# A change to a kernel

A Trainium2 kernel in raw Bass. Each change is traced through the code before it is run; then its result is given, and at the end why.

## The inputs

From the reference program:

~~~python
kernel_name = 'mk_adaln_d4_jaxref_r8_5d3a4a'
~~~

The reference program's inputs, by name, type and shape:

~~~text
L0_attn_x: float32 [1, 1024, 256]
L0_attn_Wq: float32 [1024, 256]
L0_attn_Wkv: float32 [2048, 256]
L0_attn_q_scale: float32 [128]
L0_attn_k_scale: float32 [128]
L0_attn_Wg: float32 [8, 256]
L0_attn_bg: float32 [8]
L0_attn_Wo: float32 [256, 1024]
L0_ffn_W_q: float32 [256, 128]
L0_ffn_keys: float32 [2, 64, 64]
L0_ffn_down_embed: float32 [512, 256]
L0_ffn_up_embed: float32 [512, 256]
L0_ffn_gate_w: float32 [256, 1024]
L0_ffn_up_w: float32 [256, 1024]
L0_ffn_down_w: float32 [1024, 256]
L0_c: float32 [1, 256]
L0_wmod: float32 [256, 1536]
L1_attn_Wq: float32 [256, 256]
L1_attn_bq: float32 [256]
L1_attn_Wk: float32 [256, 256]
L1_attn_bk: float32 [256]
L1_attn_Wv: float32 [256, 256]
L1_attn_bv: float32 [256]
L1_attn_Wbeta: float32 [256, 2]
L1_attn_bbeta: float32 [2]
L1_attn_Walpha: float32 [256, 2]
L1_attn_balpha: float32 [2]
L1_ffn_gate_weight: float32 [64, 256]
L1_ffn_gate_up_proj: float32 [64, 192, 256]
L1_ffn_down_proj: float32 [64, 256, 96]
L1_ffn_similarity: float32 [64, 64]
L1_c: float32 [1, 256]
L1_wmod: float32 [256, 1536]
L2_attn_Wq: float32 [256, 256]
L2_attn_Wk: float32 [256, 256]
L2_attn_Wv: float32 [256, 256]
L2_attn_Wo: float32 [256, 256]
L2_attn_conv_w: float32 [256, 1, 4]
L2_attn_conv_b: float32 [256]
L2_attn_Wig: float32 [256, 256]
L2_attn_big: float32 [256]
L2_attn_Wog: float32 [256, 256]
L2_attn_bog: float32 [256]
L2_attn_Wg: float32 [256, 16]
L2_attn_bg: float32 [16]
L2_attn_vnw: float32 [16]
L2_attn_vnb: float32 [16]
L2_attn_mnw: float32 [16]
L2_attn_mnb: float32 [16]
L2_attn_gnw: float32 [256]
L2_attn_gnb: float32 [256]
L2_attn_ln1w: float32 [256]
L2_attn_ln1b: float32 [256]
L2_attn_ln2w: float32 [256]
L2_attn_ln2b: float32 [256]
L2_attn_Wgate: float32 [256, 1024]
L2_attn_Wval: float32 [256, 1024]
L2_attn_Wout: float32 [1024, 256]
L2_ffn_gate_weight: float32 [8, 256]
L2_ffn_gate_w: float32 [8, 176, 256]
L2_ffn_up_w: float32 [8, 176, 256]
L2_ffn_down_w: float32 [8, 256, 176]
L2_ffn_sh_gate_w: float32 [352, 256]
L2_ffn_sh_up_w: float32 [352, 256]
L2_ffn_sh_down_w: float32 [256, 352]
L2_c: float32 [1, 256]
L2_wmod: float32 [256, 1536]
L3_attn_Wq: float32 [256, 2048]
L3_attn_Wk: float32 [256, 2048]
L3_attn_Wv: float32 [256, 2048]
L3_attn_Wo: float32 [2048, 256]
L3_attn_betas: float32 [1, 16, 1, 128]
L3_ffn_gate_w: float32 [8, 256]
L3_ffn_W: float32 [256, 256]
L3_ffn_atoms: float32 [64, 2048]
L3_ffn_expert_atom_weights: float32 [8, 64]
L3_ffn_importance: float32 [8, 2048]
L3_ffn_mask_idx: int32 [2048]
L3_c: float32 [1, 256]
L3_wmod: float32 [256, 1536]
~~~

## The kernel

This version passes the check below. Parts that the changes do not touch are left out, as marked.

~~~python
from contextlib import ExitStack, contextmanager
import numpy as np
import concourse.bass as bass
import concourse.mybir as mybir
F32 = mybir.dt.float32
F32R = mybir.dt.float32r
I32 = mybir.dt.int32
ACT = mybir.ActivationFunctionType
ALU = mybir.AluOpType
AX = mybir.AxisListType
P = 128
T = 1024
D = 256
DB = D // P
CH = 512
NCH = T // CH
TT = T // P
# ... lines 18 to 23 left out
    def link(self, eng, ins):
        ins.then_inc(self.sem, 1)
        self.k += 1
        if self.turn is None:
            self.done, self.k = self.done + 1, 0
            eng.wait_ge(self.sem, self.done)
        else:
            eng.wait_ge(self.sem, self.turn * self.each + (self.done + self.k))
# ... lines 32 to 36 left out
class Core:
    def __init__(self, nc, ctx, dram):
# ... lines 39 to 44 left out
        self.zeros = ctx.enter_context(nc.sbuf_tensor("zeros", [P, CH], F32))
        self.mean_w = ctx.enter_context(nc.sbuf_tensor("mean_w", [P, P], F32))
        self.eps = ctx.enter_context(nc.sbuf_tensor("eps", [P, 4], F32))
        self.bank = ctx.enter_context(nc.psum_tensor("bank", [P, 8, CH], F32))
        self.dve_chain = Chain(self.sem("dve_step"))
        self.act_chain = Chain(self.sem("act_step"))
        self.pool_chain = Chain(self.sem("pool_step"))
        self.calls = {}
    def sem(self, name):
        if self.local is None:
            return self.ctx.enter_context(self.nc.semaphore(name))
# ... lines 56 to 64 left out
    def idle_products(self, pe, count, bank=7):
# ... lines 66 to 76 left out
def chunk(c):
    return slice(c * CH, (c + 1) * CH)
def tile(t):
    return slice(t * P, (t + 1) * P)
# ... lines 81 to 97 left out
class Modulations:
# ... lines 99 to 113 left out
    def on_scalar(self, act, layers):
        for n in layers:
            act.wait_ge(self.w_in[n], 16)
            for b in range(DB):
                act.activation(self.w[n][:, b], self.w[n][:, b], ACT.Identity,
# ... lines 119 to 131 left out
    def finish(self, dve, layers, bank):
        k, step, first, count = self.k, self.k.dve_chain, layers[0], len(layers)
# ... lines 134 to 137 left out
        dve.sem_inc(self.copied, 1)
        for at in (SCALE_A, SCALE_B):
            s = mod[:, :, at:at + DB]
            step.link(dve, dve.tensor_scalar(s, s, 1.0, None, ALU.add))
        for at in (GATE_A, GATE_B):
# ... lines 143 to 173 left out
class LayerNorm:
    PIECES = 4
    W = T // PIECES
    def __init__(self, k, ctx, src, dst, scale, shift):
        self.k, self.src, self.dst, self.scale, self.shift = k, src, dst, scale, shift
        self.at = self.PIECES * k.calls.setdefault("layernorms", 0)
# ... lines 180 to 183 left out
        self.rs = ctx.enter_context(k.nc.sbuf_tensor(f"ln_rstd{self.at}", [P, T], F32))
    def piece(self, p):
        return slice(p * self.W, (p + 1) * self.W)
    def wait(self, eng, c=NCH - 1):
        for b in range(DB):
            eng.wait_ge(self.s[f"out_b{b}"], self.at + (c + 1) * self.PIECES // NCH)
    def on_tensor(self, pe):
        k, s = self.k, self.s
        for p in range(self.PIECES):
            for b in range(DB):
                last = pe.matmul(k.bank[:, p, 0:self.W], k.mean_w[:], self.src[:, b, self.piece(p)], start=(b == 0),
                                 stop=(b == DB - 1))
            last.then_inc(s["mean_ready"], 1)
        for p in range(self.PIECES):
            pe.wait_ge(s["squared"], self.at + p + 1)
            for b in range(DB):
                last = pe.matmul(k.bank[:, p, self.W:2 * self.W], k.mean_w[:], self.sq[:, b, self.piece(p)],
# ... lines 201 to 203 left out
    def on_vector(self, dve):
        k, s, dst = self.k, self.s, self.dst
        for p in range(self.PIECES):
            dve.wait_ge(s["mean_ready"], self.at + p + 1)
            dve.tensor_tensor(dst[:, :, self.piece(p)], self.src[:, :, self.piece(p)],
                              over(k.bank[:, p, 0:self.W], DB), ALU.subtract).then_inc(s["centered"], 1)
# ... lines 210 to 213 left out
        for p in range(self.PIECES):
            dve.wait_ge(s["root_ready"], self.at + p + 1)
            for b in (1, 0):
                dve.scalar_tensor_tensor(dst[:, b, self.piece(p)], dst[:, b, self.piece(p)], self.scale[:, b:b + 1],
                                         self.rs[:, self.piece(p)], ALU.mult, ALU.mult
# ... lines 219 to 222 left out
    def on_scalar(self, act):
        k, s, rs = self.k, self.s, self.rs
# ... lines 225 to 229 left out
        def shift_second(p):
            act.wait_ge(s["scaled_b1"], self.at + p + 1)
            act.activation(self.dst[:, 1, self.piece(p)], self.dst[:, 1, self.piece(p)], ACT.Identity,
                           bias=self.shift[:, 1:2]).then_inc(s["out_b1"], 1)
        for p in range(self.PIECES):
            act.wait_ge(s["var_ready"], self.at + p + 1)
            k.act_chain.link(act, act.activation(rs[:, self.piece(p)], k.bank[:, p, self.W:2 * self.W], ACT.Ln,
                                                 bias=k.eps[:, 0:1]))
            act.activation(rs[:, self.piece(p)], rs[:, self.piece(p)], ACT.Exp, scale=-0.5
# ... lines 239 to 258 left out
def gated_units(k, name, weights, units, gate, src=None, rows=None, turn=1, rows_per_turn=0, owner=None,
# ... lines 260 to 262 left out
    norm = route.norm if route else norm
    pairs = units // 2
    weighted = rows is not None
# ... lines 266 to 278 left out
    with ExitStack() as ctx:
        def sb(n, shape, dt=F32):
            return ctx.enter_context(nc.sbuf_tensor(f"{name}_{n}", shape, dt))
# ... lines 282 to 284 left out
        s = sb("s", [P, NCH, CH])
        a = sb("a", [P, NCH, CH])
        a_hi, a_lo = (sb("a_" + n, [P, NCH, CH], F32R) for n in ("hi", "lo"))
# ... lines 288 to 290 left out
        with nc.Block() as block:
            @block.sync
            def _(sp):
                def load_rows(dst, ready, g, j):
                    for p0, p1, r in owner(j):
                        sp.dma_start(dst[p0:p1], rows[bass.ds(g * rows_per_turn + r, 1)].to_broadcast(
# ... lines 297 to 329 left out
            def _(pool):
                def low_parts(u, half, out):
                    pool.wait_ge(in_hi_ready, u + 1)
                    pool.tensor_tensor(wi_lo[:, half], w[:, half, w_in_part], wi_hi[:, half].bitcast(F32),
                                       ALU.subtract).then_inc(in_split, 1)
                    pool.wait_ge(out_hi_ready, u + 1)
                    pool.tensor_tensor(wo_lo[:, out], w[:, half, w_out_part], wo_hi[:, out].bitcast(F32),
                                       ALU.subtract).then_inc(out_split, 1)
                if weighted:
                    route.on_pool(pool)
                for u in range(kept):
                    low_parts(u, u % 2, 2 + u)
                with pool.Fori(first_pair, pairs) as i:
                    for half in range(2):
                        low_parts(i * 2 + half, half, half)
            @block.tensor
            def _(pe):
# ... lines 347 to 353 left out
                def up(at, n, begin=False):
# ... lines 355 to 357 left out
                    if begin:
# ... lines 359 to 407 left out
            def _(act):
                def high_in(at, unit):
                    half = unit % 2
                    act.wait_ge(loaded[half], at * 32 + (32 + 32 * (unit // 2)))
                    act.activation(wi_hi[:, half], w[:, half, w_in_part], ACT.Identity).then_inc(in_hi_ready, 1)
                def high_out(at, unit, out):
                    half = unit % 2
                    act.wait_ge(loaded[half], at * 32 + (32 + 32 * (unit // 2)))
                    act.activation(wo_hi[:, out], w[:, half, w_out_part], ACT.Identity).then_inc(out_hi_ready, 1)
# ... lines 417 to 420 left out
                def high_act(at, n, values, first=False):
# ... lines 422 to 424 left out
                    act.activation(a_hi[:, n % 2, :], values, ACT.Identity).then_inc(hi_ready, 1)
# ... lines 426 to 434 left out
                if weighted:
                    route.on_scalar(act, -1)
                    for c in range(NCH):
                        norm.wait(act, c)
                        act.activation(src_hi[:, :, chunk(c)], src[:, :, chunk(c)], ACT.Identity
# ... lines 440 to 455 left out
                else:
# ... lines 457 to 459 left out
                    for c in range(NCH):
                        if norm:
                            norm.wait(act, c)
                        act.activation(src_hi[:, :, chunk(c)], src[:, :, chunk(c)], ACT.Identity
# ... lines 464 to 470 left out
            def _(dve):
# ... lines 472 to 491 left out
                def pair(i, first):
                    for n in range(4):
# ... lines 494 to 500 left out
                        else:
                            dve.sem_inc(gated, 1)
# ... lines 503 to 537 left out
def owners(f, count=2):
    def pieces(j):
        out, at = [], j * P
        while at < (j + 1) * P:
            end = min((at // f + 1) * f, (j + 1) * P)
            out.append((at - j * P, end - j * P, at // f))
            at = end
        if len(out) == 1:
            out = [(0, P // 2, out[0][2]), (P // 2, P, out[0][2])]
        assert len(out) == count
        return out
    return pieces
def l0_attention(k, norm):
    nc, d = k.nc, k.dram
# ... lines 552 to 564 stand in the diff
        def sb(n, shape, dt=F32):
            return ctx.enter_context(nc.sbuf_tensor("l0_" + n, shape, dt))
        wv = sb("wv", [P, DB, H * P])
        wv_hi, wv_lo = (sb("wv_" + n, [P, DB, H * P], F32R) for n in ("hi", "lo"))
        h_hi, h_lo = (sb("h_" + n, [P, DB, T], F32R) for n in ("hi", "lo"))
        w = sb("w", [P, 2, DB, 2 * P])
        w_hi, w_lo = (sb("w_" + n, [P, 2, DB, 2 * P], F32R) for n in ("hi", "lo"))
        wo = sb("wo", [P, H, D])
        wg = sb("wg", [P, DB, H])
# ... lines 574 to 579 stand in the diff
        rn = sb("rn", [P, 4, CH])
        mask = sb("mask", [P, TT, P])
# ... lines 582 to 588 stand in the diff
            def _(sp):
                sp.dma_start(w[:, 0], d["l0_wqk"][0].rearrange("(b p) n -> p b n", p=P)).then_inc(w_in[0], 16)
                sp.dma_start(wv[:], d["l0_wv"].rearrange("(b p) n -> p b n", p=P)).then_inc(s["v_w_in"], 16)
                sp.dma_start(wg[:], d["l0_wg"].rearrange("(b p) n -> p b n", p=P)).then_inc(s["v_w_in"], 16)
# ... lines 593 to 595 left out
                sp.dma_start(wo[:], d["l0_wo"].rearrange("(h p) n -> p h n", p=P)).then_inc(s["wo_in"], 16)
                for h in range(2, H):
                    sp.wait_ge(s["w_split"], h - 1)
# ... lines 599 to 601 left out
            def _(pool):
                step = k.pool_chain
                def low_parts(h):
                    pool.wait_ge(s["w_hi_ready"], h + 1)
                    pool.tensor_tensor(w_lo[:, h % 2], w[:, h % 2], w_hi[:, h % 2].bitcast(F32), ALU.subtract
                                       ).then_inc(s["w_split"], 1)
                step.link(pool, pool.memset(qk[:, :, 0:W], 0.0))
                step.link(pool, pool.memset(mask[:, TT - 1], 0.0))
                for rows, cols, sign in ((EVEN, EVEN, 1), (EVEN, ODD, -1), (ODD, EVEN, -1), (ODD, ODD, 1)):
                    part = mask[rows, TT - 1, cols]
                    step.link(pool, pool.affine_select(out=part, in_=part, compare_op=ALU.is_ge, fill=NEG, base=0,
                                                       pattern=[[-sign, W]], channel_multiplier=sign))
                step.link(pool, pool.tensor_copy(mask[:, 0:TT - 1], over(mask[:, TT - 1], TT - 1)))
                step.link(pool, pool.memset(mask[EVEN, 0, ODD], NEG))
                pool.sem_inc(s["mask_ready"], 1)
# ... lines 617 to 623 stand in the diff
                norm.on_tensor(pe)
                pe.wait_ge(s["v_w_in"], 48)
                for t in range(TT):
                    if t % (TT // NCH) == 0:
# ... lines 628 to 632 left out
                def project(n, h):
                    pe.wait_ge(s["w_split"], h + 1)
                    if h:
                        pe.wait_ge(s[side[n] + "_normed"], 2 * h)
                    for c in range(NCH):
                        if h == 0 and n == 0:
                            pe.wait_ge(s["h_split"], c + 1)
# ... lines 640 to 645 left out
                def values(t):
                    for n in range(2):
                        j = 2 * t + n
                        if j >= 2:
                            pe.wait_ge(s["v_copied"], j - 1)
# ... lines 651 to 656 left out
                def square_sums(n, h, banks):
                    for c in range(NCH):
                        pe.wait_ge(s[side[n] + "_squared"], 2 * h + c + 1)
                        pe.matmul(k.bank[:, banks[c], :], k.ones[:], sq[:, 2 * n + c, :], start=True, stop=True
                                  ).then_inc(s[side[n] + "_summed"], 1)
                def scores(h):
# ... lines 663 to 669 stand in the diff
                            width = cols.stop - cols.start
                            last = pe.matmul(out[rows, cols], qk[:, 0, at + rows.start:at + rows.stop],
# ... lines 672 to 693 stand in the diff
                    for t in range(4 * part, 4 * part + 4):
                        last = pe.transpose(k.bank[:, TURN[part], tile(t % 4)], sc[:, t, :], k.ident[:])
# ... lines 696 to 704 stand in the diff
                project(0, 0)
                project(1, 0)
                pe.wait_ge(s["wv_split"], 1)
                values(0)
                pe.wait_ge(s["gate_one"], 1)
                square_sums(0, 0, SUMS[0:2])
# ... lines 711 to 713 left out
                square_sums(1, 0, SUMS[0:2])
# ... lines 715 to 717 left out
                pe.wait_ge(s["v_copied"], 2 * TT)
                for h in range(H):
                    scores(h)
                    if h + 1 < H:
# ... lines 722 to 725 left out
                        square_sums(0, h + 1, SUMS[0:2])
                        pe.wait_ge(s["scores_read"], 2 * h + 2)
                        square_sums(1, h + 1, SUMS[2:4])
                    for c in range(NCH):
# ... lines 730 to 733 left out
                        else:
                            pe.wait_ge(s["pt_second_copied"], h)
                        if h:
                            mix_values(h - 1, c, MIX[c])
# ... lines 738 to 750 stand in the diff
                pe.wait_ge(s["wo_in"], 16)
                for m in range(DB):
                    project_out((H - 2,), m)
                for m in range(DB):
# ... lines 755 to 757 left out
            def _(act):
                step = k.act_chain
                def high_parts(h):
# ... lines 761 to 763 left out
                    act.activation(w_hi[:, h % 2], w[:, h % 2], ACT.Identity).then_inc(s["w_hi_ready"], 1)
                def values_copy(j):
                    act.wait_ge(s["v_ready"], j + 1)
                    act.activation(v[:, j // 2, chunk(j % 2)], k.bank[:, j % 2, :], ACT.Identity
                                   ).then_inc(s["v_copied"], 1)
# ... lines 769 to 775 left out
                    step.link(act, act.activation(both, both, ACT.Ln, scale=65536.0))
                    act.activation(both, both, ACT.Exp, scale=-0.5).then_inc(s[side[n] + "_root"], 1)
                def exponentials(h, part):
                    act.wait_ge(s["best_ready"], 2 * h + part + 1)
# ... lines 780 to 789 stand in the diff
                norm.on_scalar(act)
                act.preload_act_table_set(EXP_LN)
                for c in range(NCH):
                    norm.wait(act, c)
                    act.activation(h_hi[:, :, chunk(c)], k.h[:, :, chunk(c)], ACT.Identity
                                   ).then_inc(s["h_hi_ready"], 1)
# ... lines 796 to 814 left out
                for h in range(H):
# ... lines 816 to 818 left out
                    if h + 1 < H:
                        for c in range(NCH):
                            square(1, h + 1, c)
                    exponentials(h, 1)
# ... lines 823 to 833 stand in the diff
                    if h + 2 < H:
# ... lines 835 to 841 stand in the diff
                step = k.dve_chain
                for c in range(NCH):
                    dve.wait_ge(s["h_hi_ready"], c + 1)
                    dve.tensor_tensor(h_lo[:, :, chunk(c)], k.h[:, :, chunk(c)], h_hi[:, :, chunk(c)].bitcast(F32),
                                      ALU.subtract).then_inc(s["h_split"], 1)
# ... lines 847 to 858 left out
                def clamp(n, h, banks):
                    for c in range(NCH):
                        dve.wait_ge(s[side[n] + "_summed"], 2 * h + c + 1)
                        dve.tensor_scalar(rn[:, 2 * n + c, :], k.bank[:, banks[c], :], 1.0e-24, None, ALU.max
                                          ).then_inc(s[side[n] + "_clamped"], 1)
                def normalise(n, h):
                    dve.wait_ge(s[side[n] + "_root"], h + 1)
                    for c in range(NCH):
                        dve.scalar_tensor_tensor(qk[:, n, W + c * CH:W + (c + 1) * CH], k.bank[:, 4 + 2 * n + c, :],
                                                 scales[:, n:n + 1], rn[:, 2 * n + c, :], ALU.mult, ALU.mult
                                                 ).then_inc(s[side[n] + "_normed"], 1)
                def read_scores(h, part):
                    four = slice(4 * part, 4 * part + 4)
                    dve.wait_ge(s["scores_ready"], 2 * h + part + 1)
                    dve.tensor_tensor(sc[:, four], k.bank[:, SCORES[part], :].rearrange("p (t q) -> p t q", q=P),
# ... lines 874 to 878 left out
                def weigh(h, part):
                    four = slice(4 * part, 4 * part + 4)
                    dve.wait_ge(s["probs_exp"], TT * h + 4 * part + 4)
                    step.link(dve, dve.reciprocal(st[:, 3, four], st[:, 1, four]))
# ... lines 883 to 892 stand in the diff
                normalise(1, 0)
                for h in range(H):
                    for part in range(2):
                        read_scores(h, part)
                    if h + 1 < H:
                        clamp(0, h + 1, SUMS[0:2])
# ... lines 899 to 918 stand in the diff
                    last = dve.scalar_tensor_tensor(k.x[:, m, chunk(c)], k.bank[:, 4 + j, :],
                                                    k.mod[:, 0, GATE_A + m:GATE_A + m + 1], k.x[:, m, chunk(c)],
                                                    ALU.mult, ALU.add)
                last.then_inc(s["y_done"], 1)
def l0_ffn(k, norm, mods):
# ... lines 924 to 933 left out
    with ExitStack() as outer:
# ... lines 935 to 937 left out
        with ExitStack() as ctx:
            def sb(n, shape):
                return ctx.enter_context(nc.sbuf_tensor("l0f_" + n, shape, F32))
# ... lines 941 to 955 left out
            with nc.Block() as block:
# ... lines 957 to 1004 left out
                def _(act):
# ... lines 1006 to 1008 left out
                    act.activation(r[:].rearrange("p t g e -> p (t g e)"),
                                   k.bank[:, 2:4, :].rearrange("p b n -> p (b n)"), ACT.Identity
# ... lines 1011 to 1033 left out
                def _(dve):
# ... lines 1035 to 1069 left out
                    for t in range(TT):
# ... lines 1071 to 1076 left out
                        wv = w[:, t % 2, :]
                        step.link(dve, dve.scalar_tensor_tensor(wv, f[:, t % 2].rearrange("p i j -> p (i j)"),
                                                                best[:, t, TOP - 1:TOP], fe[:, t % 2, :],
                                                                ALU.is_ge, ALU.mult))
                        step.link(dve, dve.tensor_reduce(st[:, 3, t:t + 1], wv[:, 0:E - 1], AX.X, ALU.add))
                        dve.tensor_scalar(wv[:, E - 1:E], st[:, 3, t:t + 1], -1.0, 1.0, ALU.mult, ALU.add
# ... lines 1083 to 1091 left out
def l1_attention(k, norm):
    nc, d = k.nc, k.dram
    H = 2
    names = ("w_in", "z_ready", "z_abs_ready", "z_exp", "one_plus_ready", "z_ln", "gates_ready", "alpha_ready",
             "alpha_ln", "cla_ready", "qkv_ready", "qkv_biased", "k_squared", "k_sum_ready", "k_rn_ready", "k_normed",
             "la_tri_ready", "row_ready", "row_exp", "dt_ready", "dt_exp", "decay_ready", "to_end_ready", "to_end_exp",
             "kw_ready", "qk_turned", "qt_copied", "qg_ready", "st_ready", "attn_ready", "y_ready", "delta_ready",
             "state_ready", "x_added", "const_ready")
    s = {n: k.sem("l1_" + n) for n in names}
    with ExitStack() as ctx:
        def sb(n, shape):
            return ctx.enter_context(nc.sbuf_tensor("l1_" + n, shape, F32))
# ... lines 1104 to 1124 left out
        at = sb("at", [P, TT, H, P])
# ... lines 1126 to 1128 left out
        def banks(first):
# ... lines 1130 to 1132 left out
        with nc.Block() as block:
# ... lines 1134 to 1160 left out
            def _(pe):
# ... lines 1162 to 1220 left out
                for c in range(NCH):
# ... lines 1222 to 1230 left out
                    last.then_inc(s["y_ready"], 1)
                k.idle_products(pe, 1, 0)
            @block.scalar
            def _(act):
# ... lines 1235 to 1247 left out
                act.sem_inc(s["k_squared"], 1)
# ... lines 1249 to 1259 left out
                for t in range(TT):
                    act.wait_ge(s["qk_turned"], t + 1)
                    act.activation(qkt[:, t].rearrange("p a h q -> p (a h q)"), k.bank[:, t % 4, :], ACT.Identity
                                   ).then_inc(s["qt_copied"], 1)
            @block.vector
            def _(dve):
# ... lines 1266 to 1299 left out
                dve.tensor_tensor(te[:].rearrange("p t h -> p (t h)"), banks(4)[:, :, P - 1],
# ... lines 1301 to 1305 left out
                step.link(dve, dve.tensor_tensor(all_of(dt), banks(4), each(cla[:]), ALU.subtract))
# ... lines 1307 to 1325 left out
                dve.tensor_tensor(all_of(at), banks(4), all_of(dt), ALU.mult).then_inc(s["attn_ready"], 1)
                for c in range(NCH):
                    dve.wait_ge(s["y_ready"], c + 1)
# ... lines 1329 to 1333 left out
class SimilarRoute:
# ... lines 1335 to 1337 left out
    def __init__(self, k, ctx, norm):
        self.k, self.norm, E = k, norm, self.E
# ... lines 1340 to 1342 left out
        def sb(n, shape, dt=F32):
            return ctx.enter_context(k.nc.sbuf_tensor("l1f_" + n, shape, dt))
        self.rows = k.nc.dram_tensor("l1f_token_weights", (E, T), F32, kind="Internal").ap()
# ... lines 1346 to 1362 left out
    def on_sync(self, sp, part):
# ... lines 1364 to 1367 left out
        else:
            sp.wait_ge(s["eff_copied"], NCH)
            sp.dma_start(self.rows, self.eff[:]).then_inc(s["stored"], 16)
            sp.wait_ge(s["stored"], 16)
    def on_pool(self, pool):
        step, ready = self.k.pool_chain, self.s
# ... lines 1374 to 1377 left out
        step.link(pool, pool.affine_select(out=self.sim[m], in_=self.sim[m], compare_op=ALU.not_equal, fill=1.0, base=0,
                                           pattern=[[-1, self.E]], channel_multiplier=1))
        step.link(pool, pool.tensor_copy(self.mp[0:self.E], self.k.ident[0:self.E, 0:self.E]))
        pool.sem_inc(ready["sim_ready"], 1)
# ... lines 1382 to 1411 left out
    def on_scalar(self, act, at):
# ... lines 1413 to 1420 left out
        if at == 5:
            act.wait_ge(s["wt_ready"], 1)
            act.activation(self.wt[:], k.bank[:, self.WT:self.WT + 2, :].rearrange("p n q -> p (n q)"), ACT.Identity
                           ).then_inc(s["wt_copied"], 1)
        if at == 6:
            for c in range(NCH):
                act.wait_ge(s["eff_ready"], c + 1)
                act.activation(self.eff[:, chunk(c)], k.bank[0:E, self.EFF[c], :], ACT.Identity
# ... lines 1429 to 1431 left out
        step = k.dve_chain
# ... lines 1433 to 1483 left out
def l1_ffn(k, norm):
    d = k.dram
    with ExitStack() as ctx:
        weights = UnitWeights(k, ctx, "l1m", d["l1f_win"], d["l1f_wout"])
        route = SimilarRoute(k, ctx, norm)
        gated_units(k, "l1m", weights, route.E * 96 // P, gate_col(k, 1, GATE_B), rows=route.rows, turn=6,
                    rows_per_turn=8, owner=owners(96), route=route)
class HeadNorm:
    TILES = [(b, c) for b in range(DB) for c in range(NCH)]
    def __init__(self, k, ctx, name, buf, group, eps, var_bank, mean_bank=None, like=None):
        self.k, self.buf, self.group, self.eps = k, buf, group, eps
        self.var_bank, self.mean_bank = var_bank, mean_bank
        self.sq, self.rs = (like.sq, like.rs) if like else (
            ctx.enter_context(k.nc.sbuf_tensor(f"{name}_{n}", [P, DB, T], F32)) for n in ("square", "root"))
        self.mean_ready, self.centered, self.squared, self.var_ready, self.root_ready = (
            k.sem(f"{name}_{n}") for n in ("mean_ready", "centered", "squared", "var_ready", "root_ready"))
    def tile(self, m, n):
        b, c = self.TILES[n]
        return m[:, b, chunk(c)]
# ... lines 1503 to 1517 left out
    def root(self, act, n):
        act.wait_ge(self.var_ready, n + 1)
        r = self.tile(self.rs, n)
# ... lines 1521 to 1523 left out
def l2_attention(k, norm):
# ... lines 1525 to 1527 left out
    names = ("cols_in", "w_in", "wo_in", "pad_ready", "conv_ready", "silu_ready", "proj_ready",
             "proj_copied", "scanned", "mixed", "gated", "y_ready", "x_added", "w_hi_ready",
             "w_split", "h_hi_ready", "h_split", "xc_hi_ready", "xc_split")
    s = {n: k.sem("l2_" + n) for n in names}
    with ExitStack() as outer:
# ... lines 1533 to 1539 left out
        with ExitStack() as ctx:
            def sb(n, shape):
                return ctx.enter_context(nc.sbuf_tensor("l2_" + n, shape, F32))
            w = sb("w", [P, DB, PROJ * D])
            wo = sb("wo", [P, DB, D])
# ... lines 1545 to 1549 left out
            with nc.Block() as block:
                @block.sync
                def _(sp):
                    sp.dma_start(cols[:], d["l2_cols"]).then_inc(s["cols_in"], 16)
                    sp.dma_start(w[:], d["l2_w"].rearrange("(b p) n -> p b n", p=P)).then_inc(s["w_in"], 16)
                    sp.dma_start(wo[:], d["l2_wo"].rearrange("(b p) n -> p b n", p=P)).then_inc(s["wo_in"], 16)
# ... lines 1556 to 1578 left out
            with ExitStack() as inner:
                norm1 = LayerNorm(k, inner, k.h, hp[:, :, TAPS - 1:], col("ln1w"), col("ln1b"))
                with nc.Block() as block:
# ... lines 1582 to 1584 left out
                    def _(act):
                        act.wait_ge(s["w_in"], 16)
                        act.activation(w_hi[:], w[:], ACT.Identity).then_inc(s["w_hi_ready"], 1)
                        norm1.on_scalar(act)
                    @block.gpsimd
                    def _(pool):
                        pool.wait_ge(s["w_hi_ready"], 1)
                        pool.tensor_tensor(w_lo[:], w[:], w_hi[:].bitcast(F32), ALU.subtract
                                           ).then_inc(s["w_split"], 1)
            with nc.Block() as block:
                @block.tensor
                def _(pe):
                    pe.wait_ge(s["w_split"], 1)
                    for n in range(PROJ * 4):
# ... lines 1599 to 1606 left out
                        for q, (wq, xq, b) in enumerate(passes):
                            if n < NCH and q == 0:
                                pe.wait_ge(s["h_hi_ready"], n + 1)
                            if n < NCH and q == 2 * DB:
                                pe.wait_ge(s["h_split"], n + 1)
# ... lines 1612 to 1615 left out
                def _(dve):
                    step = k.dve_chain
                    for c in range(NCH):
                        dve.wait_ge(s["h_hi_ready"], c + 1)
                        dve.tensor_tensor(h_lo[:, :, chunk(c)], hp[:, :, TAPS - 1 + c * CH:TAPS - 1 + (c + 1) * CH],
                                          h_hi[:, :, chunk(c)].bitcast(F32), ALU.subtract).then_inc(s["h_split"], 1)
                    for b in range(DB):
# ... lines 1623 to 1629 left out
                        dve.sem_inc(s["conv_ready"], 1)
# ... lines 1631 to 1636 left out
                def _(act):
                    for c in range(NCH):
                        act.activation(h_hi[:, :, chunk(c)], hp[:, :, TAPS - 1 + c * CH:TAPS - 1 + (c + 1) * CH],
                                       ACT.Identity).then_inc(s["h_hi_ready"], 1)
                    act.preload_act_table(ACT.Silu)
                    for n in range(PROJ * 4):
# ... lines 1643 to 1649 left out
                        if j < IG:
                            act.activation(pr[:, j, m, chunk(c)], k.bank[:, n % 8, :], ACT.Identity
# ... lines 1652 to 1663 left out
            with nc.Block() as block:
                @block.tensor
                def _(pe):
# ... lines 1667 to 1687 left out
                    for n in range(4):
# ... lines 1689 to 1693 left out
                        last.then_inc(s["y_ready"], 1)
# ... lines 1695 to 1715 left out
                def _(dve):
# ... lines 1717 to 1734 left out
                    for b in range(DB):
# ... lines 1736 to 1740 left out
                        dve.sem_inc(s["scanned"], 1)
# ... lines 1742 to 1755 left out
                    for n in range(4):
                        c, m = n // 2, n % 2
                        dve.wait_ge(s["y_ready"], n + 1)
# ... lines 1759 to 1764 left out
class GroupRoute:
    E, GROUPS, F, UNITS, held = 8, 4, 176, 14, 8
    LOGITS, WT = 4, 5
    def __init__(self, k, ctx, norm):
        self.k, self.norm, E = k, norm, self.E
        names = ("w_in", "logits_ready", "shifted", "probs_exp", "weights_ready", "wt_ready", "wt_copied", "stored")
        self.s = {n: k.sem("l2f_" + n) for n in names}
        def sb(n, shape):
            return ctx.enter_context(k.nc.sbuf_tensor("l2f_" + n, shape, F32))
        self.rows = k.nc.dram_tensor("l2f_token_weights", (E + 1, T), F32, kind="Internal").ap()
# ... lines 1775 to 1781 left out
    def on_sync(self, sp, part):
# ... lines 1783 to 1785 left out
        else:
            sp.wait_ge(s["wt_copied"], 1)
            sp.dma_start(self.rows, self.wt[:]).then_inc(s["stored"], 16)
# ... lines 1789 to 1809 left out
    def on_scalar(self, act, at):
# ... lines 1811 to 1818 left out
        if at == 4:
            act.wait_ge(s["wt_ready"], 1)
            act.activation(self.wt[:], k.bank[0:E + 1, self.WT:self.WT + 2, :].rearrange("p n q -> p (n q)"),
                           ACT.Identity).then_inc(s["wt_copied"], 1)
    def on_vector(self, dve, at):
        k, s, E, GROUPS = self.k, self.s, self.E, self.GROUPS
        step = k.dve_chain
# ... lines 1826 to 1865 left out
def l3_attention(k, norm):
    nc, d = k.nc, k.dram
    H, HP, S = 16, 2, 64
# ... lines 1869 to 1873 left out
    EVEN, ODD = slice(0, S), slice(S, P)
    HALF = (EVEN, ODD)
    MEM, READ, Y, SCORES = 4, 6, 3, (5, 0)
# ... lines 1877 to 1886 left out
    with ExitStack() as ctx:
        def sb(n, shape, dt=F32):
            return ctx.enter_context(nc.sbuf_tensor("l3_" + n, shape, dt))
# ... lines 1890 to 1897 left out
        wo = sb("wo", [P, H, D])
# ... lines 1899 to 1911 left out
        pt = qk[:, :, 0, :].rearrange("p a (t q) -> p a t q", q=P)
# ... lines 1913 to 1917 left out
        with nc.Block() as block:
            @block.sync
            def _(sp):
# ... lines 1921 to 1925 left out
                sp.dma_start(wo[:], d["l3_wo"].rearrange("(j p) n -> p j n", p=P)).then_inc(s["wo_in"], 16)
# ... lines 1927 to 1930 left out
            def _(pool):
# ... lines 1932 to 1942 left out
                pool.sem_inc(s["const_ready"], 1)
# ... lines 1944 to 1947 left out
                pool.sem_inc(s["zeroed"], 1)
# ... lines 1949 to 1951 left out
            def _(pe):
                norm.on_tensor(pe)
                norm.wait(pe)
                def project_out(turn, begin, end):
# ... lines 1956 to 1961 left out
                    if end == Y_PARTS:
                        last.then_inc(s["y_ready"], 1)
# ... lines 1964 to 1976 left out
                def pair(i, first):
                    def projections(a, chunks):
                        for n in chunks:
                            if first and not a and n < NCH:
                                pe.wait_ge(s["h_split"], n + 1)
# ... lines 1982 to 2085 left out
                    pe.wait_ge(s["w_split"], i * DB + DB)
# ... lines 2087 to 2121 left out
            def _(act):
                norm.on_scalar(act)
                act.wait_ge(s["zeroed"], 1)
                def high_chunk(c):
                    act.activation(h_hi[:, :, chunk(c)], k.h[:, :, chunk(c)], ACT.Identity).then_inc(s["h_hi_ready"], 1)
                def high_part(i, b):
                    act.wait_ge(s["w_in"], i * 16 + 16)
                    act.activation(w_hi[:, b], w[:, b], ACT.Identity).then_inc(s["w_hi_ready"], 1)
                def pair(i, final):
# ... lines 2131 to 2138 left out
                    def values_copy(c):
                        at = V_BANKS[c]
                        act.wait_ge(s["v_ready"], i * 2 + (c + 1))
                        act.activation(v[EVEN, 4 * c:4 * c + 4, :, 0, :], k.bank[EVEN, at:at + 2, :].rearrange(
                            "p n (t a q) -> p (n t) a q", t=2, a=HP), ACT.Identity).then_inc(s["v_even_copied"], 1)
                    def keys_copy(a):
                        at = V_BANKS[a]
                        act.wait_ge(s["kt_ready"], i * HP + (a + 1))
                        act.activation(nkt[EVEN, a, :, 0, :], k.bank[EVEN, at:at + 2, :].rearrange(
                            "p n (t q) -> p (n t) q", q=P), ACT.Identity, scale=-1.0).then_inc(s["kt_even_copied"], 1)
# ... lines 2149 to 2159 left out
                    def probs_copy(a, c):
                        act.wait_ge(s["pt_ready"], i * 4 + (2 * a + c + 1))
                        act.activation(pt[:, a, 4 * c:4 * c + 4, :].rearrange("p t q -> p (t q)"), k.bank[:, c, :],
                                       ACT.Identity).then_inc(s["pt_copied"], 1)
                    def dot_scale(a):
                        act.wait_ge(s["dot_ready"], i * HP + (a + 1))
                        for o in range(2):
                            act.activation(att_by_half[:, a, o], k.bank[:, 2 + o, :].rearrange("p (t q) -> p t q", q=S),
                                           ACT.Identity, scale=bt[:, 1, a:a + 1]).then_inc(s["dot_scaled"], 1)
# ... lines 2169 to 2209 left out
            def _(dve):
# ... lines 2211 to 2214 left out
                def low_chunk(c):
                    dve.wait_ge(s["h_hi_ready"], c + 1)
                    dve.tensor_tensor(h_lo[:, :, chunk(c)], k.h[:, :, chunk(c)], h_hi[:, :, chunk(c)].bitcast(F32),
                                      ALU.subtract).then_inc(s["h_split"], 1)
                def low_part(i, b):
                    dve.wait_ge(s["w_hi_ready"], i * DB + (b + 1))
                    dve.tensor_tensor(w_lo[:, b], w[:, b], w_hi[:, b].bitcast(F32), ALU.subtract
                                      ).then_inc(s["w_split"], 1)
                def add_projection(turn):
                    dve.wait_ge(s["y_ready"], turn)
# ... lines 2225 to 2233 left out
                def add_reads(i, a, begin, end):
                    dve.wait_ge(s["turned"], i * 4 + ((3 if end == TT else 1) + a))
                    dve.wait_ge(s["dot_scaled"], i * 4 + 4)
                    for o in range(2):
                        rows = att_by_half[:, a, o, begin:end, :]
# ... lines 2239 to 2358 left out
def l3_ffn(k, norm):
# ... lines 2360 to 2371 left out
    with ExitStack() as ctx:
        def sb(n, shape, dt=F32):
            return ctx.enter_context(nc.sbuf_tensor("l3f_" + n, shape, dt))
# ... lines 2375 to 2401 left out
        with nc.Block() as block:
# ... lines 2403 to 2423 left out
            def _(pe):
# ... lines 2425 to 2458 left out
                pe.wait_ge(s["values_ready"], N // CH)
                pe.wait_ge(s["rt_split"], 1)
                pe.wait_ge(s["h_split"], NCH)
# ... lines 2462 to 2495 left out
            def _(act):
                norm.on_scalar(act)
                norm.wait(act)
                for c in range(NCH):
                    act.activation(h_hi[:, :, chunk(c)], k.h[:, :, chunk(c)], ACT.Identity
                                   ).then_inc(s["h_hi_ready"], 1)
# ... lines 2502 to 2517 left out
                for n in range(N // CH):
                    act.wait_ge(s["values_ready"], n + 1)
                    act.activation(val_all[:, chunk(n)], imp[:, chunk(n)], ACT.Identity).then_inc(s["val_hi_ready"], 1)
                def high(i, n, first=False):
# ... lines 2522 to 2524 left out
                    act.activation(a_hi[:, n % 2, :], a[:, n % 2, :], ACT.Identity).then_inc(s["hi_ready"], 1)
# ... lines 2526 to 2537 left out
            def _(dve):
# ... lines 2539 to 2548 left out
                for c in range(NCH):
                    dve.wait_ge(s["h_hi_ready"], c + 1)
                    dve.tensor_tensor(h_lo[:, :, chunk(c)], k.h[:, :, chunk(c)], h_hi[:, :, chunk(c)].bitcast(F32),
                                      ALU.subtract).then_inc(s["h_split"], 1)
# ... lines 2553 to 2584 left out
                dve.wait_ge(s["val_split"], N // CH)
# ... lines 2586 to 2660 left out
def laid_out(i):
# ... lines 2662 to 2709 left out
    two = [i["L2_attn_" + n] for n in ("ln1w", "ln1b", "ln2w", "ln2b", "vnw", "vnb", "mnw", "mnb", "gnw", "gnb",
                                       "conv_b")]
# ... lines 2712 to 2719 left out
    wi, wo = units(t(i["L2_ffn_gate_w"]), t(i["L2_ffn_up_w"]), t(i["L2_ffn_down_w"]))
# ... lines 2721 to 2744 left out
~~~

## The check

Each version is built for the chip and then run in the instruction-level simulator with its race detector on. The run must end, and the outputs must be finite and agree with the reference within bounds. A version can fail by a data race, a semaphore race, a deadlock, NaN or inf, wrong values, a read of memory that it has not written, or a refusal by the build. The simulator fills memory that was never written with NaN and refuses most reads of bytes that still belong to an earlier tile. The race detector takes semaphore waits and drains, with what follows from them, as order. Queue order serves between TensorE's matmuls and transposes, except in the row-tile case below; on another engine it does not order a compute instruction's write after an earlier compute instruction's read, whatever the distance. It also counts as data races, when nothing orders them, two engines on one PSUM bank and 32-partition quadrant, reads included; two matmuls from different row tiles of one tiling mode into one bank and quadrant; and two Pool instructions in which different Q7 cores both read or both write the same 16 partitions, the cores being counted from each operand's start partition. A wait on an engine's compute instruction covers its earlier compute instructions. Most reads of SBUF or PSUM bytes last written under another tensor's name are refused, padding included.

## Change 1, to the kernel above

~~~diff
--- before.py
+++ after.py
@@ -552,13 +552,13 @@
     H, W = 8, 64
     SCALE = 8.0
     EVEN, ODD = slice(0, W), slice(W, P)
-    SCORES, SUMS, MIX, TURN = (0, 1), (2, 3, 0, 1), ((2, 3), (0, 1)), (2, 3)
+    SCORES, SUMS, MIX, TURN = (0, 1), (2, 3, 0, 1), (2, 0), (2, 3)
     names = ("v_w_in", "v_ready", "v_copied", "g_ready", "gate_one", "gate_exp", "gates_ready", "mask_ready",
              "qscale_in", "wo_in", "q_ready", "k_ready", "q_squared", "k_squared", "q_summed", "k_summed",
              "q_clamped", "k_clamped", "q_root", "k_root", "q_normed", "k_normed", "scores_ready", "scores_read",
              "best_ready", "probs_exp", "probs_ready", "turned", "pt_first_copied", "pt_second_copied", "o_ready",
-             "o_even_copied", "o_added", "y_ready", "y_done", "h_hi_ready", "h_split", "wv_hi_ready", "wv_split", "w_hi_ready",
-             "w_split")
+             "o_copied", "y_ready", "y_done", "h_hi_ready", "h_split", "wv_hi_ready", "wv_split", "w_hi_ready",
+             "w_split", "v_moved")
     s = {n: k.sem("l0_" + n) for n in names}
     w_in = [k.sem(f"l0_w_in{n}") for n in range(2)]
     with ExitStack() as ctx:
@@ -574,6 +574,7 @@
         bg = sb("bg", [P, H])
         scales = sb("scales", [P, 2])
         v = sb("v", [P, TT, H * P])
+        v_before = sb("v_before", [P, TT, H * P])
         gates = sb("gates", [P, TT, H])
         qk = sb("qk", [P, 2, W + T])
         sq = norm.sq[:].rearrange("p b (c q) -> p (b c) q", q=CH)
@@ -582,7 +583,8 @@
         sc = sb("sc", [P, TT, P])
         st = sb("st", [P, 4, TT])
         pt = sb("pt", [P, TT, P])
-        o = sb("o", [P, H, T])
+        o_own = sb("o", [P, H - 3, T])
+        o = [o_own[:, h] for h in range(H - 3)] + [wv[:, 0], wv[:, 1], norm.rs[:]]
         side = ("q", "k")
         with nc.Block() as block:
             @block.sync
@@ -617,7 +619,15 @@
                 low_parts(0)
                 pool.wait_ge(s["wv_hi_ready"], 1)
                 pool.tensor_tensor(wv_lo[:], wv[:], wv_hi[:].bitcast(F32), ALU.subtract).then_inc(s["wv_split"], 1)
-                for h in range(1, H):
+                low_parts(1)
+                step.link(pool, pool.memset(v_before[ODD, 0, :], 0.0))
+                for t in range(TT):
+                    pool.wait_ge(s["v_copied"], 2 * t + 2)
+                    step.link(pool, pool.tensor_copy(v_before[EVEN, t, :], v[EVEN, t, :]))
+                    if t + 1 < TT:
+                        step.link(pool, pool.tensor_copy(v_before[ODD, t + 1, :], v[ODD, t, :]))
+                pool.sem_inc(s["v_moved"], 1)
+                for h in range(2, H):
                     low_parts(h)
             @block.tensor
             def _(pe):
@@ -663,7 +673,7 @@
                     for n in range(2):
                         pe.wait_ge(s[side[n] + "_normed"], 2 * h + 2)
                     if h >= 2:
-                        pe.wait_ge(s["o_added"], 2 * h - 2)
+                        pe.wait_ge(s["o_copied"], 2 * h - 2)
                     for t in range(TT):
                         at, out = W + t * P, k.bank[:, SCORES[t // 4], (t % 4) * P:(t % 4 + 1) * P]
                         for rows, cols, key in ((EVEN, EVEN, at), (ODD, slice(0, P), at), (EVEN, ODD, at - W)):
@@ -672,22 +682,15 @@
                                              qk[:, 1, key:key + width], start=True, stop=True)
                         if t % 4 == 3:
                             last.then_inc(s["scores_ready"], 1)
-                def mix_values(h, c, banks):
+                def mix_values(h, c, bank):
                     by = slice(h * P, (h + 1) * P)
-                    rows = pt[:].rearrange("p t q -> p (t q)")
-                    even, odd = (k.bank[:, n, :] for n in banks)
                     pe.wait_ge(s["pt_second_copied" if c else "pt_first_copied"], h + 1)
-                    first = 4 * c * P
-                    before = max(4 * c - 1, 0)
-                    for n in range(4):
-                        t = 4 * c + n
-                        pe.matmul(even[:, tile(n)], v[EVEN, t, by], rows[EVEN, tile(t)], start=True, stop=True)
-                        if n == 0:
-                            pe.matmul(odd[:, 0:W], v[ODD, before, by], rows[ODD, first:first + W], start=True,
-                                      stop=True)
-                        begin, end = n * P + W, min((n + 1) * P + W, CH)
-                        last = pe.matmul(odd[:, begin:end], v[ODD, t, by], rows[ODD, first + begin:first + end],
-                                         start=True, stop=True)
+                    if h == 0:
+                        pe.wait_ge(s["v_moved"], 1)
+                    for t in range(4 * c, 4 * c + 4):
+                        out = k.bank[:, bank, tile(t % 4)]
+                        pe.matmul(out[:, EVEN], v_before[:, t, by], pt[:, t, EVEN], start=True, stop=True)
+                        last = pe.matmul(out[:, ODD], v[:, t, by], pt[:, t, ODD], start=True, stop=True)
                     last.then_inc(s["o_ready"], 1)
                 def turn_probs(h, part):
                     pe.wait_ge(s["probs_ready"], 2 * h + part + 1)
@@ -696,9 +699,9 @@
                     last.then_inc(s["turned"], 1)
                 def project_out(heads, m):
                     for h in heads:
-                        pe.wait_ge(s["o_added"], 2 * h + 2)
+                        pe.wait_ge(s["o_copied"], 2 * h + 2)
                         for c in range(NCH):
-                            last = pe.matmul(k.bank[:, 4 + 2 * m + c, :], wo[:, h, tile(m)], o[:, h, chunk(c)],
+                            last = pe.matmul(k.bank[:, 4 + 2 * m + c, :], wo[:, h, tile(m)], o[h][:, chunk(c)],
                                              start=(h == 0), stop=(h == H - 1), skip_group_check=True)
                             if h == H - 1:
                                 last.then_inc(s["y_ready"], 1)
@@ -738,13 +741,13 @@
                     if h == H - 1:
                         project_out(range(H - 2), 0)
                     if h:
-                        pe.wait_ge(s["o_added"], 2 * h - 1)
+                        pe.wait_ge(s["o_copied"], 2 * h - 1)
                     turn_probs(h, 0)
                     if h + 2 < H:
                         project(0, h + 2)
                     turn_probs(h, 1)
                 project_out(range(H - 2), 1)
-                pe.wait_ge(s["o_added"], 2 * H - 2)
+                pe.wait_ge(s["o_copied"], 2 * H - 2)
                 pe.wait_ge(s["pt_second_copied"], H)
                 for c in range(NCH):
                     mix_values(H - 1, c, MIX[c])
@@ -780,10 +783,9 @@
                     for t in range(4 * part, 4 * part + 4):
                         act.activation(sc[:, t, :], sc[:, t, :], ACT.Exp, bias=st[:, 0, t:t + 1],
                                        accum_out=st[:, 1, t:t + 1]).then_inc(s["probs_exp"], 1)
-                def even_copy(h, c):
+                def mixed_copy(h, c):
                     act.wait_ge(s["o_ready"], 2 * h + c + 1)
-                    act.activation(o[:, h, chunk(c)], k.bank[:, MIX[c][0], :], ACT.Identity
-                                   ).then_inc(s["o_even_copied"], 1)
+                    act.activation(o[h][:, chunk(c)], k.bank[:, MIX[c], :], ACT.Identity).then_inc(s["o_copied"], 1)
                 high_parts(0)
                 act.wait_ge(s["v_w_in"], 48)
                 act.activation(wv_hi[:], wv[:], ACT.Identity).then_inc(s["wv_hi_ready"], 1)
@@ -823,11 +825,11 @@
                     if h + 1 < H:
                         root(0, h + 1)
                     if h:
-                        even_copy(h - 1, 0)
+                        mixed_copy(h - 1, 0)
                     if h + 1 < H:
                         root(1, h + 1)
                     if h:
-                        even_copy(h - 1, 1)
+                        mixed_copy(h - 1, 1)
                     act.wait_ge(s["turned"], 2 * h + 1)
                     act.activation(pt[:, 0:4, :].rearrange("p t q -> p (t q)"), k.bank[:, TURN[0], :], ACT.Identity
                                    ).then_inc(s["pt_first_copied"], 1)
@@ -835,7 +837,7 @@
                         for c in range(NCH):
                             square(0, h + 2, c)
                 for c in range(NCH):
-                    even_copy(H - 1, c)
+                    mixed_copy(H - 1, c)
             @block.vector
             def _(dve):
                 norm.on_vector(dve)
@@ -883,10 +885,6 @@
                     step.link(dve, dve.tensor_tensor(st[:, 3, four], st[:, 3, four], gates[:, four, h], ALU.mult))
                     dve.tensor_tensor(sc[:, four], sc[:, four], over(st[:, 3, four], P, 2), ALU.mult
                                       ).then_inc(s["probs_ready"], 1)
-                def add_sides(h, c):
-                    dve.wait_ge(s["o_even_copied"], 2 * h + c + 1)
-                    dve.tensor_tensor(o[:, h, chunk(c)], o[:, h, chunk(c)], k.bank[:, MIX[c][1], :], ALU.add
-                                      ).then_inc(s["o_added"], 1)
                 clamp(0, 0, SUMS[0:2])
                 clamp(1, 0, SUMS[0:2])
                 normalise(0, 0)
@@ -899,20 +897,14 @@
                     weigh(h, 0)
                     if h + 1 < H:
                         clamp(1, h + 1, SUMS[2:4])
-                    if h:
-                        add_sides(h - 1, 0)
                     if h + 1 < H:
                         normalise(0, h + 1)
                     weigh(h, 1)
                     if h + 1 < H:
                         normalise(1, h + 1)
-                    if h:
-                        add_sides(h - 1, 1)
                     dve.wait_ge(s["turned"], 2 * h + 2)
                     dve.tensor_copy(pt[:, 4:8, :].rearrange("p t q -> p (t q)"), k.bank[:, TURN[1], :]
                                     ).then_inc(s["pt_second_copied"], 1)
-                for c in range(NCH):
-                    add_sides(H - 1, c)
                 for j in range(4):
                     m, c = j // 2, j % 2
                     dve.wait_ge(s["y_ready"], j + 1)
~~~

### Trace

1. Hunks in order.
- `MIX` becomes single banks (2, 0); `o_even_copied` and `o_added` give way to `o_copied`; `v_moved` is new.
- New SBUF tensor `v_before` [128, 8, 1024] fp32.
- `o` becomes a list: five rows of `o_own`, then `wv[:, 0]`, `wv[:, 1]`, `norm.rs[:]` for heads 5, 6, 7.
- Pool: `low_parts(1)`, a memset and 15 copies into `v_before`, `sem_inc(v_moved)`, then `low_parts(2..7)`.
- `scores`, `project_out` and the main loop wait on `o_copied` with the old counts.
- `mix_values`: two full-partition matmuls per tile into one bank.
- ScalarE: `mixed_copy` writes `o[h]` from bank `MIX[c]`.
- VectorE: `add_sides` and all its calls removed.

2. Space. `v_before` adds 8·1024·4 = 32768 bytes per partition; `o` shrinks from 32768 to 5·1024·4 = 20480. Net growth is 12288 bytes. Several allocations are left out, so the total cannot be formed.

3. Values of the mix. `scores` writes (EVEN rows, EVEN cols) from keys `at`, (ODD rows, all cols) from keys `at`, and (EVEN rows, ODD cols) from keys `at - W`. After the transpose, `pt[:, t, EVEN]` holds for even queries the tile's even keys on partitions 0-63 and the previous tile's odd keys on 64-127. `v_before[EVEN, t] = v[EVEN, t]` and `v_before[ODD, t+1] = v[ODD, t]` match that. Odd queries use `v[:, t]` whole. For t = 0 the odd half is zero from the memset, and `mask[EVEN, 0, ODD]` is `NEG`. All 16 half-tiles of `v_before` have a writer: even t = 0..7, odd t = 0 by memset, odd t = 1..7 by copy. Each matmul has `start=True, stop=True` on its own 64 columns, so nothing accumulates, and 4 tiles × 128 columns fill the 512 that `mixed_copy` reads. The arithmetic agrees with the old sum of two sides.

4. Pool copies. Operands are fp32 SBUF, legal for GpSimd. `values_copy(j)` writes `v[:, j // 2, chunk(j % 2)]`, so tile t is complete at `v_copied` = 2t+2: 2 for t = 0, 10 for t = 4, 16 for t = 7. Input and output of each copy start at the same partition. Do the copies clash over Q7 cores? Each passes through `step.link`, whose printed body increments on completion and waits before the next instruction, so memset and copies are serial, and `sem_inc(v_moved)` follows the last wait. `low_parts(1)` is unlinked, but it touches `w_lo`, `w`, `w_hi`, bytes that the memset of `v_before` does not share. TensorE reads `v_before` after `v_moved >= 1` at h == 0, and later heads follow on the same queue.

5. Does delaying `low_parts(2)` behind the copies form a cycle? The copies need `v_copied` = 16, which TensorE itself awaits before `scores(0)`; the first printed use of `w_split >= 3` is `project(0, 2)` inside trip 0. From Pool the `values` calls need only `wv_split`, issued earlier there. The order of `high_parts(1)` against `values_copy` on ScalarE is in lines 796-814, left out; Pool's copies feed neither.

6. Counts of `o_copied`. Trip h of ScalarE makes increments 2h-1 and 2h; the tail makes 15 and 16. These equal the old `o_added` counts: `scores(2)` waits 2, `turn_probs(1, 0)` waits 1, `project_out` of head 7 waits 16. On ScalarE, `mixed_copy(h-1, 0)` stands where `even_copy` stood, so each count arrives no later than before and no wait cycle is added.

7. Aliased outputs. `wv` was last read by ScalarE's `wv_hi` copy and by Pool's `wv_lo` subtract. `mixed_copy(5, 0)` waits `o_ready >= 11`, from a matmul behind `pe.wait_ge(s["wv_split"], 1)`, and Pool's subtract waited `wv_hi_ready`; both readers are covered. `norm.rs` is [128, 1024], read by VectorE in `on_vector` before `h_split`, which TensorE waits on in `project(0, 0)`. The views keep their tensors' names for write and read. `values` lines 651-656 are left out, and all lie before `v_copied` = 16.

8. Bank 0, ScalarE read in `mixed_copy(h-1, 1)` (count 2h) against `scores(h+1)`. For h+1 ≥ 2 the wait is 2(h+1)-2 = 2h. Closed by that line. The tail `mix_values(7, 1, 0)` follows `o_copied >= 14`, which covers head 6.

9. Bank 2, `mixed_copy(h-1, 0)` (count 2h-1) against `turn_probs(h, 0)` with `TURN[0]` = 2: closed by `pe.wait_ge(s["o_copied"], 2 * h - 1)`. The mix into bank 2 follows `pt_first_copied >= h`; its order after `clamp(0, h+1)` on bank 2 rests on lines 730-733, left out and unchanged, and the old mix wrote banks 2 and 3 at the same point, a superset.

10. What did `o_added` carry from VectorE that `o_copied` does not? A wait on `add_sides(h-1, 0)` covered `clamp(0, h+1)` (banks 2, 3), `weigh(h, 0)` and `clamp(1, h+1)`. Now `turn_probs(h, 0)` waits `probs_ready >= 2h+1`, raised by `weigh(h, 0)`, which is issued after `clamp(0, h+1)`; a wait covers the engine's earlier instructions, so banks 2 and 3 are free. `turn_probs(h, 1)` waits `weigh(h, 1)`. A wait on `add_sides(h-1, 1)` before `scores(h+1)` covered `clamp(1, h+1)` on banks 0, 1 and `read_scores(h)`; `k_normed >= 2(h+1)+2` comes from `normalise(1, h+1)`, later on VectorE than both.

11. Does VectorE lose an order from the removed `o_even_copied` waits? After `add_sides(h-1, 0)` came `normalise(0, h+1)`, with its own `q_root` wait. It overwrites `qk`, read by `scores(h)`, which `read_scores` covered through `scores_ready`. `weigh(h, 1)` waits `probs_exp`. The copy into `pt[:, 4:8]` overwrites what `mix_values(h-1, 1)` read; `turned >= 2h+2` comes from a later TensorE instruction and covers it. That copy reads bank 3 while ScalarE may read banks 0 and 2, which differ. The final update of `k.x` waits `y_ready`.

12. Can bank 3 be rewritten before VectorE's copy of it ends? `square_sums(0, h+2)` writes banks 2, 3 in trip h+1 before the mix waits. Lines 722-725 that precede it are left out. In the old code `add_sides(h-1, 1)` stood before that copy, so the `o_added` it raised did not cover it, and the removal takes nothing away here.

13. Row tiles. The new matmuls take all 128 partitions of both operands, so they share one row tile, and the Trainium skill (PSUM — Partial Sum Buffer) states that matmuls start and complete in program order. The even/odd row-tile pair of the old mix is gone.

14. Weighing. No printed line yields a race, a cycle, an unwritten read or a wrong value. The open points are the 12288 extra bytes, which may exceed SBUF, and Pool core overlap between the unlinked `low_parts` and the half-partition instructions, which touch different tensors. The riskiest new access is TensorE's read of `v_before`, closed by `pe.wait_ge(s["v_moved"], 1)` after the last linked copy. The version is expected to pass.

Verdict before the run: it passes the check (chance of passing: 77 in 100).

### Result

The version failed with a data race.

~~~text
RaceCondition: Serialization hazard (Pool instruction with Q7 core 4 writing SBUF partitions 64-79 then Pool instruction with Q7 core 0 writing SBUF partitions 64-79): the earlier instruction is Pool instruction #26 and engine Pool is only synchronized with Pool instructions through #25 when the current instruction issues; two Q7 cores both reading, or both writing, the same 16 SBUF partitions at the same time can corrupt data and hang the Pool engine (seen on trn2 hardware). Make the Pool engine wait for the earlier instruction's completion before it issues the current one.
Earlier instruction:
I-222 :  PL TensorTensor wait:S[l0_w_hi_ready]>=2 out=[dt.float32r@l0_w_lo_set+512:[[1024, 128], [1, 512]]] in=[dt.float32@l0_w_set+512:[[1024, 128], [1, 512]], dt.float32@l0_w_hi_set+512:[[1024, 128], [1, 512]]] op=AluOpType.subtract  update:S[l0_w_split]++1
Current instruction:
I-223 :  PL Memset out=[dt.float32@l0_v_before_set+524288:[[8192, 64], [1, 1024]]] mode=Const constant=0  update:S[pool_step]++1
~~~

## Trying a fix

The earlier instruction, #26, is the subtract of `low_parts(1)`: its operands start at partition 0, so Q7 core 4 writes partitions 64-79 of `l0_w_lo`. The current instruction is `pool.memset(v_before[ODD, 0, :], 0.0)`. Its offset 524288 is 64 rows of 8192, so it starts at partition 64, and core 0 writes 64-79. The subtract raises `w_split` but Pool does not wait for it; `step.link` waits only after the memset. Step 4 dismissed the pair because the tensors differ, yet the hazard goes by partitions, and step 14 left it open. One repair is to make Pool wait for that subtract before the added memset. Its own second increment of `w_split` supplies this. Every later copy is linked, including the one before `low_parts(2)`, so no other printed place has the slip.

~~~diff
--- before.py
+++ after.py
@@ -621,4 +621,5 @@
                 pool.tensor_tensor(wv_lo[:], wv[:], wv_hi[:].bitcast(F32), ALU.subtract).then_inc(s["wv_split"], 1)
                 low_parts(1)
+                pool.wait_ge(s["w_split"], 2)
                 step.link(pool, pool.memset(v_before[ODD, 0, :], 0.0))
                 for t in range(TT):
~~~

Only `low_parts` raises `w_split`, so the count 2 means that `low_parts(1)` has completed; the wait covers Pool's earlier instructions too. The third increment comes from Pool after this wait, so it cannot race with it, and no cycle arises because both increments are issued before it. No space is added. The remaining risk is a fault elsewhere in the change that this early stop hid, likely at PSUM banks whose waits are left out. Chance of passing: 84 in 100.

The patched version passed the check.

The run confirms that the wait cures the race and that no other fault stops the version in the simulator; the patched version was not run on a chip. The whole change stays. Pool gives up only the overlap of `low_parts(1)` with the memset. Another place, untried, is to move the linked memset before `low_parts(0)`: waiting on the first linked copy would then cover `low_parts(1)` before any `ODD` copy.

## Why change 1 failed

The check's description gives the rule: unordered Pool instructions race when different Q7 cores both read or both write the same 16 partitions; here both write. Before the change, the half-partition `mask` instructions were linked, and Pool's later instructions in the block started at partition 0.

The Trainium skill (GPSIMD Engine Reference) agrees that consecutive Pool instructions are no barrier between cores. Whether they meet on a chip depends on timing; this version was not run on one.

The trace in hindsight. Step 4 stood on the exact pair and closed it wrongly: "`low_parts(1)` is unlinked, but it touches `w_lo`, `w`, `w_hi`, bytes that the memset of `v_before` does not share." It tested for shared bytes, while the stated rule concerns shared partitions written by different cores. Step 14 named the overlap as an open point but weakened it with "which touch different tensors". The printed code was enough: `w_lo[:, h % 2]` starts at partition 0, `ODD` is `slice(W, P)` with `W` = 64, and `link` waits after its instruction, not before.

Step 5 has a small slip: `sp.wait_ge(s["w_split"], h - 1)` also reaches 3, at h = 4; it has no bearing on the result. Step 2 miscounts the space, and step 14 repeats it: 12288 bytes is what `o` gives back (32768 - 20480), so with the 32768 of `v_before` the net growth is 20480 bytes per partition. That growth is also in the patched version, which passed, so it was no fault.

To carry over. When two Pool instructions have no completion wait between them, whichever comes first, count the Q7 cores from each operand's start partition and compare writes with writes and reads with reads, even across different tensors. A link that waits after its instruction does not order it behind the one before.
